# A change to a kernel

A Trainium2 kernel in raw Bass. Each change is traced through the code before it is run; then its result is given, and at the end why.

## The inputs

The reference program's inputs, by name, type and shape:

~~~text
x: float32 [32, 64, 256]
ctx_2048: float32 [32, 64, 256]
mask_1xSxS2_ff0: float32 [1, 64, 64]
L0_attn_Wq: float32 [256, 256]
L0_attn_Wk: float32 [256, 128]
L0_attn_Wv: float32 [256, 128]
L0_attn_Wo: float32 [256, 256]
L0_attn_lam_q1: float32 [8]
L0_attn_lam_k1: float32 [8]
L0_attn_lam_q2: float32 [8]
L0_attn_lam_k2: float32 [8]
L0_attn_g: float32 [16]
L0_xattn_W: float32 [64, 64]
L0_ffn_select_weight: float32 [8, 256, 8]
L0_ffn_select_mean_diff: float32 [8, 256]
L0_ffn_imp_center: float32 [8]
L0_ffn_imp_slope: float32 [8]
L0_ffn_lora_update: float32 [8, 256, 8]
L0_ffn_lora_degen: float32 [8, 256, 8]
L0_ffn_bias_w: float32 [8, 256]
L0_ffn_debias_w: float32 [8, 256]
L1_attn_A_log: float32 [32]
L1_attn_D: float32 [32]
L1_attn_B_w: float32 [64, 256]
L1_attn_B_b: float32 [64]
L1_attn_C_w: float32 [64, 256]
L1_attn_C_b: float32 [64]
L1_attn_dt_w: float32 [32, 256]
L1_attn_dt_b: float32 [32]
L1_attn_out_w: float32 [256, 256]
L1_attn_out_b: float32 [256]
L1_xattn_Wq: float32 [256, 2048]
L1_xattn_bq: float32 [2048]
L1_xattn_Wk: float32 [256, 512]
L1_xattn_bk: float32 [512]
L1_xattn_Wv: float32 [256, 512]
L1_xattn_bv: float32 [512]
L1_xattn_Wo: float32 [2048, 256]
L1_xattn_qn_w: float32 [128]
L1_xattn_kn_w: float32 [128]
L1_ffn_Wg: float32 [8, 256, 256]
L1_ffn_Wu: float32 [8, 256, 256]
L1_ffn_Wd: float32 [8, 256, 256]
L1_ffn_Ga: float32 [2, 256, 64]
L1_ffn_Gb: float32 [2, 64, 256]
L1_ffn_Ua: float32 [2, 256, 64]
L1_ffn_Ub: float32 [2, 64, 256]
L1_ffn_Da: float32 [2, 256, 64]
L1_ffn_Db: float32 [2, 64, 256]
L1_ffn_Wr: float32 [256, 8]
L1_ffn_temperature: float32 [1]
~~~

## The kernel

This version passes the check below. Parts that the changes do not touch are left out, as marked.

~~~python
import math
from contextlib import ExitStack
import numpy as np
import concourse.bass as bass
from concourse import mybir
F32 = mybir.dt.float32
F32R = mybir.dt.float32r
BF16 = mybir.dt.bfloat16
ALU = mybir.AluOpType
ACT = mybir.ActivationFunctionType
AX = mybir.AxisListType
P = 128
BATCH, SEQ, E = 32, 64, 256
TILES = BATCH * SEQ // P
# ... lines 15 to 41 left out
class RowNorm:
    def __init__(self, core, stage, scope, count=TILES):
        nc = core.nc
        sb = lambda name, shape: scope.enter_context(nc.sbuf_tensor(f"{stage}_{name}", shape, F32))
        self.core, self.count = core, count
# ... lines 47 to 72 left out
    def normalise(self, out, t):
        return self.core.nc.vector.tensor_scalar(
            out, self.core.x[:, t, :], self.mean[:, bass.ts(t, 1)], self.rstd[:, bass.ts(t, 1)],
            ALU.subtract, ALU.mult)
# ... lines 77 to 79 left out
        self.core = core
# ... lines 81 to 87 left out
        core = self.core
# ... lines 89 to 92 left out
        core = self.core
# ... lines 94 to 131 left out
def differential_attention(core, stacks):
    nc, dram, ps, ident = core.nc, core.dram, core.psum, core.ident
    with ExitStack() as scope:
        sb = lambda name, shape, dt=F32: scope.enter_context(nc.sbuf_tensor(f"da_{name}", shape, dt))
        sem = lambda name: core.sem(f"da_{name}")
        first_rows, ln = FirstRows(core), RowNorm(core, "da", scope)
# ... lines 138 to 148 left out
        xn, xT = sb("xn", [P, E]), sb("xT", [P, E])
# ... lines 150 to 196 left out
        def started(t, first):
            return not isinstance(t, int) or t >= first
        def at(t, turn):
            return isinstance(t, int) and t == turn
# ... lines 201 to 237 left out
        def _(pool):
# ... lines 239 to 262 left out
            def turn(t, valid):
# ... lines 264 to 284 left out
                for k in range(2):
                    if at(t, NORM_TURN + 2 + k):
# ... lines 287 to 291 left out
        def _(act):
            act.preload_act_table_set(EXP_LN)
            ln.on_scalar(act)
            def turn(t, valid):
                if isinstance(t, int) and t == -2:
# ... lines 297 to 331 left out
                if valid(t + 3):
                    act.wait_ge(xT_psum, t + 4)
                    nc.scalar.copy(xT[:], ps[:, 3, 0:E]).then_inc(xT_ready, 1)
                if valid(t + 1):
                    exponentials(1)
                if valid(t + 1):
                    if at(t, -1):
                        act.wait_ge(context_loaded, 16 * TILES // RING)
                    nc.scalar.copy(k_parts[:, t + 1, 0], context[:, t + 1]).then_inc(k_highs, 1)
                if at(t, NORM_TURN):
                    first_ln.on_scalar(act)
                if at(t, NORM_TURN + 1):
# ... lines 344 to 348 left out
        def _(dve):
            first_rows.on_vector(dve)
            ln.on_vector(dve)
            nc.vector.memset(rms_eps[:], RMS_EPS)
            dve.wait_ge(ln.ready, 1)
# ... lines 354 to 359 left out
            pair = lambda a: a.rearrange("p (g h) -> p g h", h=2)
            quad = lambda a: a.rearrange("p (g h d) -> p g h d", h=2, d=D_DV)
            spread = lambda a: pair(a)[:, :, :, None].to_broadcast([P, D_HEADS // 2, 2, D_DV])
# ... lines 363 to 374 left out
            def turn(t, valid):
# ... lines 376 to 387 left out
                if at(t, NORM_TURN + 1):
# ... lines 389 to 391 left out
                    for n in range(RING):
                        first_ln.normalise(q_rows[:, n], n).then_inc(q_rows_ready, 1)
                if valid(t + 3):
                    if started(t, -2):
                        dve.wait_ge(xT_psum, t + 3)
                    ln.normalise(xn[:], t + 3).then_inc(xn_ready, 1)
# ... lines 398 to 421 left out
                if valid(t):
                    dve.wait_ge(heads_rows, t + 1)
                    for r in range(2):
                        nc.vector.reciprocal(pair(inv[:, r]), sums[r]).then_inc(inv_ready, 1)
                    dve.wait_ge(inv_ready, 2 * t + 2)
                    if isinstance(t, int) and t == 0:
# ... lines 428 to 439 left out
                if at(t, NORM_TURN):
                    dve.wait_ge(stats_done, RING)
                    first_ln.on_vector(dve)
                if isinstance(t, int) and t == -3:
                    lambda_dots()
                if isinstance(t, int) and t == -1:
# ... lines 446 to 449 left out
        def _(pe):
            pe.wait_ge(first_rows.ident_loaded, 16)
            def turn(t, valid):
                def score(r):
                    banks = (2 + 2 * r, 3 + 2 * r)
                    for bank in banks:
                        nc.tensor.matmul(ps[:, bank, :], ident_bf[:], causal[:], start=True, stop=False, skip_group_check=True)
                    for b in range(2):
                        for half, bank in enumerate(banks):
                            rows = slice(64 * half, 64 * half + 64)
                            done = nc.tensor.matmul(
                                ps[64 * b:64 * b + 64, bank, :], rot[rows, r * P + 64 * b:r * P + 64 * b + 64],
                                keys[rows, :, 64 * b:64 * b + 64], start=False, stop=True, skip_group_check=True)
                    done.then_inc(scored[r], 1)
# ... lines 464 to 471 left out
                if valid(t + 1):
# ... lines 473 to 477 left out
                    score(0)
# ... lines 479 to 482 left out
                if valid(t + 1):
# ... lines 484 to 487 left out
                    score(1)
# ... lines 489 to 531 left out
                if valid(t + 3):
# ... lines 533 to 535 left out
                    elif valid(t + 2):
                        pe.wait_ge(rot_parts, t + 3)
                    if isinstance(t, int) and t == -3:
                        pe.wait_ge(loaded, LOADS)
                        pe.wait_ge(wo_scaled, KC)
                    for m in range(6):
                        for c in range(KC):
                            nc.tensor.matmul(ps[:, 4 + m // 3, (m % 3) * P:(m % 3 + 1) * P], w_qk[:, c, m * P:(m + 1) * P],
                                             xT[:, c * P:(c + 1) * P], start=(c == 0), stop=(c == KC - 1))
                    for c in range(KC):
                        done = nc.tensor.matmul(ps[:, 4, 3 * P:4 * P], xT[:, c * P:(c + 1) * P], w_v[:, c],
# ... lines 547 to 549 left out
def feature_attention(core, stacks):
    nc, dram, ps, ident = core.nc, core.dram, core.psum, core.ident
    with ExitStack() as scope:
        sb = lambda name, shape, dt=F32: scope.enter_context(nc.sbuf_tensor(f"fa_{name}", shape, dt))
        sem = lambda name: core.sem(f"fa_{name}")
        ln = RowNorm(core, "fa", scope)
# ... lines 556 to 598 left out
        def started(t, first):
            return not isinstance(t, int) or t >= first
# ... lines 601 to 635 left out
        def _(dve):
# ... lines 637 to 651 left out
            def turn(t, ring, rounds, valid):
                if isinstance(t, int) and t == 0:
                    dve.wait_ge(ln.ready, 1)
                    nc.vector.tensor_scalar(ln.rstd[:], ln.rstd[:], C_HD ** -0.5, None, ALU.mult).then_inc(scaled_rstd, 1)
                    dve.wait_ge(scaled_rstd, 1)
                if valid(t + 3) and started(t, 1):
                    dve.wait_ge(split_done, t)
                    ln.normalise(rows[:], t + 3).then_inc(rows_ready, 1)
                for b in range(2):
                    for g in range(4):
# ... lines 662 to 664 left out
                        if isinstance(t, int) and t == -1 and (b, g) == (1, 1):
                            ln.on_vector(dve)
# ... lines 667 to 676 left out
        def _(act):
# ... lines 678 to 698 left out
            def turn(t, ring, rounds, valid):
# ... lines 700 to 734 left out
                if valid(t + 1):
                    if isinstance(t, int) and t == -1:
                        act.wait_ge(cleared_values, 2)
                    values_of(t + 1, ring(1))
                if isinstance(t, int) and t == -1:
                    ln.on_scalar(act)
# ... lines 741 to 744 left out
        def _(pool):
# ... lines 746 to 768 left out
            def turn(t, ring, rounds, valid):
                if valid(t + 3) and started(t, 1):
                    split(t + 3, ring(3))
                if isinstance(t, int) and t == -1:
# ... lines 773 to 785 left out
        def _(pe):
            def score_for_max(tile, slot, round, b, h):
                if (b, h) == (0, 0) and started(tile, RING):
                    pe.wait_ge(stacked[slot], LOADS * round)
                if not isinstance(tile, int) or 8 * b + h >= 2 or tile:
# ... lines 791 to 795 left out
            def score(t, slot, b, g):
                if g == 0:
                    pe.wait_ge(max_stacked[b], 16 * t + 16)
                if not isinstance(t, int) or 8 * t + 4 * b + g >= 2:
                    pe.wait_ge(exp_done, 8 * t + (4 * b + g - 1))
                for h in range(2):
                    for k in range(2):
                        done = nc.tensor.matmul(ps[:, 2 + 2 * (g % 2) + h, k * E:(k + 1) * E],
                                                k_stack[0:STACK_ROWS, slot, b, 2 * g + h, k * P:(k + 1) * P],
                                                q_stack[0:STACK_ROWS, slot, b, 2 * g + h, :], start=True, stop=True)
                done.then_inc(scored, 1)
# ... lines 807 to 831 left out
            def turn(t, ring, rounds, valid):
                def heads(b, g):
                    if valid(t + 1):
                        score_for_max(t + 1, ring(1), rounds(1), b, 2 * g)
                    if valid(t):
                        score(t, ring(0), b, g)
# ... lines 838 to 870 left out
                if valid(t + 1):
                    if isinstance(t, int) and t == -1:
# ... lines 873 to 875 left out
                    elif valid(t):
# ... lines 877 to 889 left out
F_N, F_S, F_H = 8, 8, 8
F_SEL, F_UPD = F_N * F_S, F_N * F_H
F_IN = F_SEL + F_N + F_UPD
# ... lines 893 to 898 left out
LEVELS = SEQ.bit_length() - 1
S_GROUP = 4
S_GROUPS = TILES // S_GROUP
HALF = TILES // 2
class GroupNorm(RowNorm):
    def __init__(self, core, stage, scope):
        super().__init__(core, stage, scope)
        self.offset = scope.enter_context(core.nc.sbuf_tensor(f"{stage}_ln_offset", [P, TILES], F32))
        self.eps_set, self.offsets = core.sem(f"{stage}_ln_eps_set"), core.sem(f"{stage}_ln_offsets")
    def moments_of(self, dve, g):
        nc, of = self.core.nc, slice(g * S_GROUP, (g + 1) * S_GROUP)
# ... lines 910 to 918 left out
    def rstd_of(self, act, g):
        nc, of = self.core.nc, slice(g * S_GROUP, (g + 1) * S_GROUP)
        act.wait_ge(self.var_ready, g + 1)
        nc.scalar.activation(self.log_var[:, of], self.var[:, of], ACT.Ln, bias=self.eps[:]).then_inc(self.log_ready, 1)
        act.wait_ge(self.log_ready, g + 1)
        nc.scalar.activation(self.rstd[:, of], self.log_var[:, of], ACT.Exp, scale=-0.5).then_inc(self.ready, 1)
# ... lines 925 to 929 left out
def selected_state_space(core, staged, w_q_high, w_q_low):
    nc, dram, ps, ident = core.nc, core.dram, core.psum, core.ident
    with ExitStack() as scope:
        sb = lambda name, shape, dt=F32: scope.enter_context(nc.sbuf_tensor(f"fs_{name}", shape, dt))
        sem = lambda name: core.sem(f"fs_{name}")
        lnf, ln = GroupNorm(core, "fs_f", scope), GroupNorm(core, "fs_s", scope)
        w_in = sb("w_in", [P, KC, F_IN])
# ... lines 937 to 940 left out
        shift_parts, shift = sb("shift_parts", [P, KC, F_IN]), sb("shift", [P, F_IN])
        raw, dist, gate, hot = (sb(name, [P, HALF, F_N]) for name in ("raw", "dist", "gate", "hot"))
        length, best, pick, keep, move = (sb(name, [P, TILES]) for name in ("length", "best", "pick", "keep", "move"))
        chosen = sb("chosen", [P, 2, S_GROUP, F_ROWS])
        chosenT = sb("chosenT", [F_ROWS, 2, S_GROUP * P])
# ... lines 946 to 952 left out
        xT = sb("xT", [P, 2, KC, S_GROUP * P])
        b_rows, c_rows = sb("b_rows", [S_STATE, 2, S_GROUP * P]), sb("c_rows", [S_STATE, 2, S_GROUP * P])
        dt, dt_tail, dA = (sb(name, [P, TILES, S_HEADS]) for name in ("dt", "dt_tail", "dA"))
        scoresT = sb("scoresT", [P, TILES, P])
        same, same_dot = sb("same", [P, S_GROUP, P]), sb("same_dot", [P, TILES])
# ... lines 958 to 963 left out
        proj = work[:, 0:TILES * F_IN].rearrange("p (t f) -> p t f", t=TILES)
        squares = work[:, TILES * F_IN:TILES * F_IN + HALF * F_SEL].rearrange("p (t f) -> p t f", t=HALF)
# ... lines 966 to 968 left out
        xn_by_dve, xn_by_act, xT_psum, xT_ready, f_projected, proj_ready = (
            sem(n) for n in ("xn_by_dve", "xn_by_act", "xT_psum", "xT_ready", "f_projected", "proj_ready"))
# ... lines 971 to 975 left out
        xn_kept_ready, projected, bc_ready, dt_raw, scored, scores_ready = (
            sem(n) for n in ("xn_kept_ready", "projected", "bc_ready", "dt_raw", "scored", "scores_ready"))
# ... lines 978 to 980 left out
        inputs_ready, own_ready, biased, level_ready, level_psum, outputs_ready, sums_ready, y_psum, yT_ready, out_psum, x_ready, stats_done = (
            sem(n) for n in ("inputs_ready", "own_ready", "biased", "level_ready", "level_psum", "outputs_ready", "sums_ready",
                             "y_psum", "yT_ready", "out_psum", "x_ready", "stats_done"))
        F_LOADS, WEIGHT_LOADS, LOADS = 6 * 16, 4 * 16, 6 * 16
        Q_PIECE, Q_PIECES = 512, KC * Q_COLS // 512
        w_q_high_flat, w_q_low_flat = (half[:].rearrange("p c q -> p (c q)") for half in (w_q_high, w_q_low))
        by_head = lambda a: a.rearrange("p (h d) -> p h d", d=S_HD)
        by_update = lambda a, width: a.rearrange("p (n s) -> p n s", s=width)
        XT_BANK, F_BANK, DT_BANK, BACK_BANK, SPANS_BANK, TURNED_BANK, SCORES_BANK, SHIFT_BANK = 0, 2, 3, 4, 4, 6, 6, 7
# ... lines 990 to 995 stand in the diff
        def pipeline(eng, turn, before):
            first = 3
            rounds = (TILES - before - first) // 2
            exists = lambda k: 0 <= k < TILES
            for t in range(-before, first):
                turn(t, lambda d: (t + d) % 2, exists)
            with eng.Fori(0, rounds) as i:
                for r in range(2):
# ... lines 1004 to 1006 left out
        def started(t, first):
            return not isinstance(t, int) or t >= first
        block = scope.enter_context(nc.Block())
        @block.sync
        def _(sp):
            for out, src in ((w_in[:], chunked(dram["ff_w_in"])), (debias[:], chunked(dram["ff_debias"])), (w_back[0:F_ROWS], dram["ff_w_back"]),
# ... lines 1013 to 1026 left out
        def _(pool):
            nc.gpsimd.memset(chosen[:], 0.0).then_inc(zeroed, 1)
            pool.wait_ge(zeroed, 1)
            def choose(g):
# ... lines 1031 to 1033 left out
                local = slice(g % 2 * S_GROUP, (g % 2 + 1) * S_GROUP)
                nc.gpsimd.tensor_tensor(chosen[:, g % 2, :, 0:F_UPD].rearrange("p t (n s) -> p t n s", s=F_H),
                                        proj[:, of_group(g), F_UPD_AT:].rearrange("p t (n s) -> p t n s", s=F_H),
                                        hot[:, local, :, None].to_broadcast([P, S_GROUP, F_N, F_H]), ALU.mult).then_inc(chosen_ready, 1)
                nc.gpsimd.tensor_copy(chosen[:, g % 2, :, F_UPD:F_MOVE], hot[:, local]).then_inc(chosen_ready, 1)
                nc.gpsimd.tensor_copy(chosen[:, g % 2, :, F_MOVE], move[:, of_group(g)]).then_inc(chosen_ready, 1)
            def add_bias(g):
                pool.wait_ge(xn_kept_ready, S_GROUP * (g + 1))
                pool.wait_ge(moved_stats, S_GROUP * (g + 1))
# ... lines 1043 to 1055 left out
            for g in range(S_GROUPS):
                add_bias(g)
            def turn(t, place, valid):
                if isinstance(t, int) and t == 0:
                    split_queries(0, 2)
                if valid(t + 2):
                    if isinstance(t, int) and t + 2 in (0, S_GROUP):
                        pool.wait_ge(decay_dt_ready, S_GROUPS if t + 2 else 1)
# ... lines 1064 to 1068 left out
                if valid(t + 1):
                    if isinstance(t, int) and t + 1 in (0, 3):
                        pool.wait_ge(own_done, S_GROUPS if t + 1 else 1)
                    if started(t, 1):
                        pool.wait_ge(y_psum, t)
                    nc.gpsimd.tensor_tensor(by_head(own_rows[:, place(1)]), by_head(xn_kept[:, t + 1, :]), per_head(own[:, t + 1, :]),
                                            ALU.mult).then_inc(own_ready, 1)
            pipeline(pool, turn, 2)
            split_queries(2, Q_PIECES)
# ... lines 1078 to 1085 stand in the diff
                if u >= 2:
                    if u - 2 < S_GROUPS:
                        act.wait_ge(f_projected, 2 * (u - 2) + 2)
                    else:
                        act.wait_ge(projected, u - 2 - S_GROUPS + 1)
                for c in range(KC):
                    act.wait_ge(xT_psum, KC * u + c + 1)
                    nc.scalar.copy(xT[:, u % 2, c], ps[:, XT_BANK + c, :]).then_inc(xT_ready, 1)
            def squared(h):
                act.wait_ge(proj_ready, 4 * (h + 1))
                if h:
                    act.wait_ge(gate_step, GATE_STEPS)
                nc.scalar.activation(squares, proj[:, h * HALF:(h + 1) * HALF, 0:F_SEL], ACT.Square).then_inc(squares_ready, 1)
            def gate_exponentials(h):
                act.wait_ge(z_ready, h + 1)
                nc.scalar.activation(gate[:], raw[:], ACT.Exp).then_inc(gate_exp, 1)
            def keep_turned(g):
                act.wait_ge(turned, g + 1)
                if g >= 2:
                    act.wait_ge(back, 2 * (g - 2) + 2)
                nc.scalar.copy(chosenT[:, g % 2], ps[0:F_ROWS, TURNED_BANK, :]).then_inc(chosenT_ready, 1)
            def normalise(g):
                act.wait_ge(ln.offsets, g + 1)
                for t in tiles_of(g):
                    ln.normalise_on_scalar(xn_kept[:, t, :], t).then_inc(xn_kept_ready, 1)
# ... lines 1111 to 1116 left out
            def softplus_tail(g):
                act.wait_ge(soft_abs, g + 1)
                nc.scalar.activation(dt_tail[:, of_group(g)], dt_tail[:, of_group(g)], ACT.Exp, scale=-1.0).then_inc(tail_exp, 1)
                act.wait_ge(tail_exp, g + 1)
                nc.scalar.activation(dt_tail[:, of_group(g)], dt_tail[:, of_group(g)], ACT.Ln, bias=1.0).then_inc(tail_log, 1)
            def keep_scores(g):
                act.wait_ge(scored, g + 1)
                nc.scalar.copy(scoresT[:, of_group(g)].rearrange("p t q -> p (t q)"), ps[:, SCORES_BANK, :]).then_inc(scores_ready, 1)
            def decays(g):
                act.wait_ge(spans_psum, g + 1)
                for k in range(2):
                    levels = slice(k * LEVELS // 2, (k + 1) * LEVELS // 2)
                    nc.scalar.activation(decay[:, of_group(g), levels].rearrange("p t m h -> p m t h"),
                                         ps[:, SPANS_BANK + k, 0:LEVELS // 2 * P].rearrange("p (m t h) -> p m t h", m=LEVELS // 2, t=S_GROUP),
                                         ACT.Exp).then_inc(decay_ready, 1)
            def query_highs(first, last):
                for k in range(first, last):
                    columns = slice(2 * k * Q_PIECE, 2 * (k + 1) * Q_PIECE)
                    nc.scalar.copy(w_q_high_flat[:, columns], staged[:, columns]).then_inc(w_q_highs, 1)
            act.wait_ge(lnf.var_ready, 1)
# ... lines 1137 to 1189 stand in the diff
                if valid(t):
                    act.wait_ge(y_psum, t + 1)
                    nc.scalar.copy(yT[:, place(0)], ps[:, 6, 0:E]).then_inc(yT_ready, 1)
            pipeline(act, turn, 2)
        @block.vector
        def _(dve):
            def rows_for_update(g):
                for t in tiles_of(g):
                    lnf.normalise(xn_kept[:, t, :], t).then_inc(xn_by_dve, 1)
            def shift_terms():
                dve.wait_ge(f_loaded, F_LOADS)
                for c in range(KC):
                    mean = w_in[:, c, F_MEAN:F_MEAN + F_N]
                    nc.vector.tensor_tensor(by_update(shift_parts[:, c, 0:F_SEL], F_S), by_update(w_in[:, c, 0:F_SEL], F_S),
                                            mean[:, :, None].to_broadcast([P, F_N, F_S]), ALU.mult).then_inc(shift_step, 1)
                    nc.vector.scalar_tensor_tensor(shift_parts[:, c, F_MEAN:F_MEAN + F_N], mean, 0.5, mean, ALU.mult, ALU.mult).then_inc(shift_step, 1)
                    nc.vector.tensor_tensor(by_update(shift_parts[:, c, F_UPD_AT:], F_H), by_update(w_in[:, c, F_UPD_AT:], F_H),
                                            debias[:, c, :, None].to_broadcast([P, F_N, F_H]), ALU.mult).then_inc(shift_step, 1)
            def shifted(g):
                if g == 0:
                    dve.wait_ge(shift_ready, 1)
# ... lines 1211 to 1217 stand in the diff
                dve.wait_ge(length_step, 1)
                nc.vector.scalar_tensor_tensor(length[:], length[:], float(E), lnf.var[:], ALU.mult, ALU.mult).then_inc(length_step, 1)
            def gates(h):
                of = slice(h * HALF, (h + 1) * HALF)
                base = GATE_STEPS * h
                across = lambda a: a[:, of, None].to_broadcast([P, HALF, F_N])
                every = lambda a: a[:, None, :].to_broadcast([P, HALF, F_N])
                dve.wait_ge(proj_ready, 4 * (h + 1))
                dve.wait_ge(length_step, 2)
                nc.vector.scalar_tensor_tensor(dist[:], proj[:, of, F_MEAN:F_MEAN + F_N], -2.0, across(length), ALU.mult, ALU.add).then_inc(gate_step, 1)
# ... lines 1228 to 1250 left out
                nc.vector.tensor_tensor(keep[:, of], keep[:, of], lnf.rstd[:, of], ALU.mult).then_inc(gate_step, 1)
                dve.wait_ge(gate_step, base + 13)
                nc.vector.tensor_reduce(pick[:, of], gate[:], AX.X, ALU.max).then_inc(gate_step, 1)
                nc.vector.scalar_tensor_tensor(move[:, of], lnf.mean[:, of], -1.0, keep[:, of], ALU.mult, ALU.mult).then_inc(moves, 1)
                dve.wait_ge(gate_step, base + 14)
                dve.wait_ge(moves, 3 * h + 1)
                if h:
                    dve.wait_ge(chosen_ready, 6)
                nc.vector.tensor_tensor(hot[:], gate[:], across(pick), ALU.is_equal).then_inc(moves, 1)
                nc.vector.tensor_scalar(keep[:, of], keep[:, of], 1.0, None, ALU.add).then_inc(moves, 1)
                dve.wait_ge(moves, 3 * h + 3)
                nc.vector.tensor_tensor(hot[:], hot[:], across(best), ALU.mult).then_inc(hot_ready, 1)
            def update(g):
                for t in tiles_of(g):
                    dve.wait_ge(back, 2 * g + t % S_GROUP // 2 + 1)
# ... lines 1266 to 1271 stand in the diff
                dve.wait_ge(moved_stats, S_GROUP * (g + 1))
                ln.moments_of(dve, g)
            def offsets(g):
                dve.wait_ge(ln.ready, g + 1)
                ln.offset_of(of_group(g)).then_inc(ln.offsets, 1)
            every = lambda a: a[:, None, :].to_broadcast([P, S_GROUP, S_HEADS])
            def raw_steps(g):
                dve.wait_ge(projected, g + 1)
                nc.vector.tensor_tensor(dt[:, of_group(g)], ps[:, DT_BANK, g * P:(g + 1) * P].rearrange("p (t h) -> p t h", t=S_GROUP),
# ... lines 1281 to 1283 left out
            def soft_steps(g):
                dve.wait_ge(tail_log, g + 1)
                nc.vector.scalar_tensor_tensor(dt[:, of_group(g)], dt[:, of_group(g)], 0.0, dt_tail[:, of_group(g)], ALU.max, ALU.add).then_inc(soft_step, 1)
                dve.wait_ge(soft_step, g + 1)
                dve.wait_ge(rate_ready, 1)
                nc.vector.scalar_tensor_tensor(dA[:, of_group(g)], dt[:, of_group(g)], -1.0, every(rate), ALU.mult, ALU.mult).then_inc(dA_ready, 1)
            def own_terms(g):
                dve.wait_ge(scores_ready, g + 1)
                nc.vector.tensor_tensor(same[:], scoresT[:, of_group(g)], ident[:, None, :].to_broadcast([P, S_GROUP, P]), ALU.mult).then_inc(own_step, 1)
                dve.wait_ge(own_step, 3 * g + 1)
                nc.vector.tensor_reduce(same_dot[:, of_group(g)], same[:], AX.X, ALU.add).then_inc(own_step, 1)
                dve.wait_ge(own_step, 3 * g + 2)
                dve.wait_ge(soft_step, g + 1)
                nc.vector.tensor_tensor(own[:, of_group(g)], dt[:, of_group(g)], same_dot[:, of_group(g), None].to_broadcast([P, S_GROUP, S_HEADS]),
                                        ALU.mult).then_inc(own_step, 1)
                dve.wait_ge(own_step, 3 * g + 3)
                nc.vector.tensor_tensor(own[:, of_group(g)], own[:, of_group(g)], every(skip), ALU.add).then_inc(own_done, 1)
            def decayed_steps(g):
                dve.wait_ge(decay_ready, 2 * g + 2)
# ... lines 1303 to 1308 stand in the diff
            nc.vector.memset(lnf.eps[:], LN_EPS)
            stats = core.row_stats[:]
            nc.vector.tensor_tensor(lnf.sum2[:], stats[:, :, 1], stats[:, :, 4], ALU.add).then_inc(lnf.moments, 1)
            nc.vector.tensor_tensor(lnf.half[:], stats[:, :, 1], stats[:, :, 4], ALU.subtract).then_inc(lnf.moments, 1)
            nc.vector.tensor_tensor(lnf.spread[:], stats[:, :, 2], stats[:, :, 5], ALU.add).then_inc(lnf.moments, 1)
            dve.wait_ge(lnf.moments, 3)
            nc.vector.tensor_scalar(lnf.mean[:], lnf.sum2[:], 0.5, None, ALU.mult).then_inc(lnf.moments, 1)
            nc.vector.scalar_tensor_tensor(lnf.half[:], lnf.half[:], 0.25, lnf.half[:], ALU.mult, ALU.mult).then_inc(lnf.moments, 1)
            dve.wait_ge(lnf.moments, 5)
            nc.vector.scalar_tensor_tensor(lnf.var[:], lnf.spread[:], 1.0 / E, lnf.half[:], ALU.mult, ALU.add).then_inc(lnf.var_ready, 1)
# ... lines 1319 to 1328 stand in the diff
            shifted(2)
# ... lines 1330 to 1359 stand in the diff
                    if started(t, 1):
                        dve.wait_ge(sums_ready, t)
                    dve.wait_ge(level_psum, t + 1)
                    nc.vector.tensor_tensor(outputs.rearrange("p m (h d) -> p m h d", d=S_HD),
                                            ps[:, 3 * place(0):3 * place(0) + 3, :].rearrange("p k (m h d) -> p (k m) h d", m=2, d=S_HD),
                                            decay[:, t, :, :, None].to_broadcast([P, LEVELS, S_HEADS, S_HD]), ALU.mult).then_inc(outputs_ready, 1)
                    dve.wait_ge(outputs_ready, t + 1)
                    nc.vector.tensor_tensor(sums[:, place(0)], outputs[:, 0:LEVELS // 2], outputs[:, LEVELS // 2:], ALU.add).then_inc(sums_ready, 1)
                if valid(t + 2) and started(t, 0):
                    scores_by_level(t + 2, place(2))
# ... lines 1370 to 1372 left out
                    nc.vector.tensor_tensor(core.x[:, t - 1, :], core.x[:, t - 1, :], ps[:, 7, 0:E],
                                            ALU.add).then_inc(x_ready, 1)
                    dve.wait_ge(x_ready, t)
                    nc.vector.bn_stats(core.row_stats[:, t - 1, :], core.x[:, t - 1, :]).then_inc(stats_done, 1)
            pipeline(dve, turn, 2)
            dve.wait_ge(stats_done, TILES)
        @block.tensor
        def _(pe):
            def turn_rows(u):
# ... lines 1382 to 1391 stand in the diff
                    for k in range(S_GROUP):
                        done = nc.tensor.transpose(ps[:, XT_BANK + c, k * P:(k + 1) * P], xn_kept[:, g * S_GROUP + k, c * P:(c + 1) * P], ident[:])
                    done.then_inc(xT_psum, 1)
            def shift_rows():
                pe.wait_ge(shift_step, 1 + 3 * KC)
                for c in range(KC):
                    done = nc.tensor.matmul(ps[:, SHIFT_BANK, 0:F_IN], ones[:], shift_parts[:, c], start=(c == 0), stop=(c == KC - 1))
                done.then_inc(shift_psum, 1)
# ... lines 1400 to 1411 stand in the diff
                pe.wait_ge(chosen_ready, 3 * (g + 1))
                if g >= 1:
                    pe.wait_ge(chosenT_ready, g)
                for u in range(S_GROUP):
                    done = nc.tensor.transpose(ps[0:F_ROWS, TURNED_BANK, u * P:(u + 1) * P], chosen[:, g % 2, u], ident[:])
# ... lines 1417 to 1422 stand in the diff
                    for at in range(2):
                        u = 2 * k + at
                        done = nc.tensor.matmul(ps[:, BACK_BANK + k, at * E:(at + 1) * E], chosenT[:, g % 2, u * P:(u + 1) * P], w_back[0:F_ROWS],
                                                start=True, stop=True)
                    done.then_inc(back, 1)
            def project(g):
                pe.wait_ge(xT_ready, KC * (S_GROUPS + g + 1))
                if g == 0:
                    pe.wait_ge(proj_ready, 2 * S_GROUPS)
# ... lines 1432 to 1435 left out
                for c in range(KC):
                    nc.tensor.matmul(ps[:, bc_bank(g), :], w_bc[:, c], xT[:, g % 2, c], start=(c == 0), stop=(c == KC - 1))
                for u in range(S_GROUP):
                    for c in range(KC):
                        t = g * S_GROUP + u
                        done = nc.tensor.matmul(ps[:, DT_BANK, t * S_HEADS:(t + 1) * S_HEADS], xT[:, g % 2, c, u * P:(u + 1) * P], w_dt[:, c],
                                                start=(c == 0), stop=(c == KC - 1))
                done.then_inc(projected, 1)
            def score(g):
                pe.wait_ge(bc_ready, 2 * (g + 1))
                if g == 0:
                    pe.wait_ge(chosenT_ready, S_GROUPS)
                if g >= 1:
                    pe.wait_ge(scores_ready, g)
                for u in range(S_GROUP):
                    tokens = slice(u * P, (u + 1) * P)
                    done = nc.tensor.matmul(ps[:, SCORES_BANK, tokens], b_rows[:, g % 2, tokens], c_rows[:, g % 2, tokens], start=True, stop=True)
                done.then_inc(scored, 1)
            def span(g):
                pe.wait_ge(dA_ready, g + 1)
                if g == 0:
                    pe.wait_ge(x_moved, TILES)
                if g >= 1:
                    pe.wait_ge(decay_ready, 2 * g)
                for m in range(LEVELS):
                    k, at = SPANS_BANK + m // (LEVELS // 2), m % (LEVELS // 2)
                    done = nc.tensor.matmul(ps[:, k, at * P:(at + 1) * P], spans[:, m], dA[:, of_group(g)].rearrange("p t h -> p (t h)"), start=True, stop=True)
                done.then_inc(spans_psum, 1)
# ... lines 1464 to 1502 stand in the diff
                    pe.wait_ge(inputs_ready, t + 2)
                    if isinstance(t, int) and t == -1:
                        pe.wait_ge(bc_ready, 2 * S_GROUPS)
                    if isinstance(t, int) and t == 0:
                        pe.wait_ge(dt_raw, S_GROUPS)
                        pe.wait_ge(decay_ready, 2 * S_GROUPS)
                    if started(t, 1):
                        pe.wait_ge(outputs_ready, t)
# ... lines 1511 to 1522 left out
                if valid(t):
                    pe.wait_ge(own_ready, t + 1)
                    pe.wait_ge(sums_ready, t + 1)
                    if isinstance(t, int) and t == 0:
                        pe.wait_ge(scores_ready, S_GROUPS)
# ... lines 1528 to 1535 left out
G_HEADS, G_KV, G_HD = 16, 4, 128
# ... lines 1537 to 1541 left out
        done = nc.tensor.matmul(out, lhsT[i], rhs[j], start=start and k == 0, stop=stop and k == 2)
    return done
def grouped_attention(core, raw, w_q_high, w_q_low):
    nc, dram, ps, ident = core.nc, core.dram, core.psum, core.ident
    with ExitStack() as scope:
        sb = lambda name, shape, dt=F32: scope.enter_context(nc.sbuf_tensor(f"ga_{name}", shape, dt))
        sem = lambda name: core.sem(f"ga_{name}")
        ln = RowNorm(core, "ga", scope)
# ... lines 1550 to 1602 left out
        def started(t, first):
            return not isinstance(t, int) or t >= first
# ... lines 1605 to 1623 left out
        def _(pool):
# ... lines 1625 to 1632 left out
            def turn(t, valid):
# ... lines 1634 to 1639 left out
                if isinstance(t, int) and t == -2:
# ... lines 1641 to 1643 left out
                if isinstance(t, int) and t == -2:
# ... lines 1645 to 1648 left out
                if isinstance(t, int) and t == -1:
# ... lines 1650 to 1657 left out
                if isinstance(t, int) and t == -1:
                    pool.wait_ge(w_o_highs, 1)
                    w_o_lows(0, 2)
                if isinstance(t, int) and t == 0:
# ... lines 1662 to 1664 left out
        def _(act):
            ln.on_scalar(act)
# ... lines 1667 to 1686 left out
            def turn(t, valid):
                if isinstance(t, int) and t == -1:
# ... lines 1689 to 1700 left out
                if isinstance(t, int) and t == -1:
# ... lines 1702 to 1733 left out
                if isinstance(t, int) and t == -2:
# ... lines 1735 to 1749 left out
        def _(dve):
            ln.on_vector(dve)
            nc.vector.memset(rms_eps[:], RMS_EPS).then_inc(consts_set, 1)
            dve.wait_ge(ln.ready, 1)
# ... lines 1754 to 1780 left out
            def turn(t, valid):
                if isinstance(t, int) and t == -1:
                    gains()
                if valid(t + 2):
                    ln.normalise(xn[:], t + 2).then_inc(xn_ready, 1)
# ... lines 1786 to 1798 left out
                if isinstance(t, int) and t == -1:
# ... lines 1800 to 1829 left out
                if isinstance(t, int) and t == -1:
# ... lines 1831 to 1842 left out
        def _(pe):
# ... lines 1844 to 1851 left out
            def mix(n, pair):
                bank = 4 if pair else 6
                for j in (2 * pair, 2 * pair + 1):
                    of, columns, at = slice(j * G_HD, (j + 1) * G_HD), slice(j * E, (j + 1) * E), slice((j % 2) * E, (j % 2 + 1) * E)
                    for k, (value, prob) in enumerate(((values_high, probsT_high), (values_low, probsT_high), (values_high, probsT_low))):
                        for b in range(2):
                            half = slice(SEQ * b, SEQ * b + SEQ)
                            done = nc.tensor.matmul(ps[:, bank + b, at], value[half, of], prob[half, columns], start=(k == 0), stop=(k == 2))
# ... lines 1860 to 1874 left out
            def turn(t, valid):
# ... lines 1876 to 1904 left out
                if isinstance(t, int) and t == -1:
# ... lines 1906 to 1919 left out
                if valid(t - 1):
                    if isinstance(t, int) and t == 1 or not isinstance(t, int):
# ... lines 1922 to 1933 left out
                if valid(t + 1):
                    if isinstance(t, int) and t == -1:
# ... lines 1936 to 1970 left out
def mixture(core):
    nc, dram, ps, ident = core.nc, core.dram, core.psum, core.ident
    with ExitStack() as scope:
        sb = lambda name, shape, dt=F32: scope.enter_context(nc.sbuf_tensor(f"mo_{name}", shape, dt))
        sem = lambda name: core.sem(f"mo_{name}")
        ln = RowNorm(core, "mo", scope)
# ... lines 1977 to 1984 left out
        xn, xT = sb("xn", [P, 4, 2, E]), sb("xT", [P, 4, KC, 2 * P])
# ... lines 1986 to 2035 left out
        def _(pool):
            def x_low(p):
                pool.wait_ge(xT_highs, p + 1)
                pool.wait_ge(xT_ready, p + 1)
                nc.gpsimd.tensor_tensor(xT_low[:, p], xT[:, p % 4], xT_high[:, p].bitcast(F32), ALU.subtract).then_inc(xT_lows, 1)
# ... lines 2041 to 2058 left out
        def _(act):
            ln.on_scalar(act)
            def keep_xT(p):
                act.wait_ge(xT_psum, p + 1)
                if p >= 4:
                    act.wait_ge(routed, p - 3)
                    act.wait_ge(xT_lows, p - 3)
                nc.scalar.copy(xT[:, p % 4].rearrange("p c t -> p (c t)"), ps[:, TURN_BANK + p % 2, :]).then_inc(xT_ready, 1)
# ... lines 2067 to 2083 left out
            keep_xT(0)
            weight_high(0, GATE)
            weight_high(0, UP)
            keep_xT(1)
            weight_high(0, DOWN)
            act.preload_act_table_set("silu_and_others")
            for s in range(STEPS):
# ... lines 2091 to 2097 left out
                if s < 3:
                    keep_xT(2 * s + 2)
                    keep_xT(2 * s + 3)
# ... lines 2101 to 2121 left out
        def _(dve):
            across = lambda a: a[:, :, None].to_broadcast([P, TILES, M_EXPERTS])
            every = lambda a: a[:, None, :].to_broadcast([P, TILES, M_EXPERTS])
            def normalise(p):
                if p >= 4:
                    dve.wait_ge(xT_psum, p - 3)
                for u in range(2):
                    ln.normalise(xn[:, p % 4, u], 2 * p + u).then_inc(xn_ready, 1)
# ... lines 2130 to 2246 left out
            ln.on_vector(dve)
            dve.wait_ge(ln.ready, 1)
            normalise(0)
            normalise(1)
            x_high(0)
            first_low(GATE)
            normalise(2)
            first_low(UP)
            normalise(3)
            x_high(1)
            first_low(DOWN)
            for s in range(STEPS):
# ... lines 2259 to 2268 left out
                if s < 2:
                    normalise(2 * s + 4)
                    normalise(2 * s + 5)
# ... lines 2272 to 2277 left out
        def _(pe):
# ... lines 2279 to 2288 left out
            def route_x(p):
# ... lines 2290 to 2292 left out
                for u in range(2):
                    t = 2 * p + u
                    for c in range(KC):
                        done = nc.tensor.matmul(ps[:, LOGITS_BANK, t * M_EXPERTS:(t + 1) * M_EXPERTS], xT[:, p % 4, c, u * P:(u + 1) * P],
# ... lines 2297 to 2310 left out
            def widen(s):
# ... lines 2312 to 2316 left out
                elif p == 0:
# ... lines 2318 to 2375 left out
        core = Core(nc, ctx, dram)
# ... lines 2377 to 2471 left out
~~~

## The check

Each version is built for the chip and then run in the instruction-level simulator with its race detector on. The run must end, and the outputs must be finite and agree with the reference within bounds. A version can fail by a data race, a semaphore race, a deadlock, NaN or inf, wrong values, a read of memory that it has not written, or a refusal by the build. The simulator fills memory that was never written with NaN and refuses most reads of bytes that still belong to an earlier tile. The race detector takes semaphore waits and drains, with what follows from them, as order. Queue order serves between TensorE's matmuls and transposes, except in the row-tile case below; on another engine it does not order a compute instruction's write after an earlier compute instruction's read, whatever the distance. It also counts as data races, when nothing orders them, two engines on one PSUM bank and 32-partition quadrant, reads included; two matmuls from different row tiles of one tiling mode into one bank and quadrant; and two Pool instructions in which different Q7 cores both read or both write the same 16 partitions, the cores being counted from each operand's start partition. A wait on an engine's compute instruction covers its earlier compute instructions. Most reads of SBUF or PSUM bytes last written under another tensor's name are refused, padding included.

## Change 1, to the kernel above

~~~diff
--- before.py
+++ after.py
@@ -990,6 +990,8 @@
         of_group = lambda g: slice(g * S_GROUP, (g + 1) * S_GROUP)
         tiles_of = lambda g: range(g * S_GROUP, (g + 1) * S_GROUP)
         GATE_STEPS = 14
+        def update_bank(g):
+            return F_BANK + g % 2 * 2
         def bc_bank(g):
             return 2 if g % 2 == 0 else 7
         per_head = lambda a: a[:, :, None].to_broadcast([P, S_HEADS, S_HD])
@@ -1078,8 +1080,7 @@
         @block.scalar
         def _(act):
             def rows_for_update(g):
-                if g == 1:
-                    act.wait_ge(lnf.offsets, 1)
+                act.wait_ge(lnf.offsets, 1)
                 for t in tiles_of(g):
                     lnf.normalise_on_scalar(xn_kept[:, t, :], t).then_inc(xn_by_act, 1)
             def keep_xT(u):
@@ -1137,53 +1138,52 @@
             nc.scalar.activation(lnf.log_var[:], lnf.var[:], ACT.Ln, bias=lnf.eps[:]).then_inc(lnf.log_ready, 1)
             act.wait_ge(lnf.log_ready, 1)
             nc.scalar.activation(lnf.rstd[:], lnf.log_var[:], ACT.Exp, scale=-0.5).then_inc(lnf.ready, 1)
-            rows_for_update(1)
             keep_xT(0)
+            rows_for_update(2)
             keep_xT(1)
             act.wait_ge(shift_psum, 1)
             nc.scalar.copy(shift[:], ps[:, SHIFT_BANK, 0:F_IN]).then_inc(shift_ready, 1)
-            rows_for_update(3)
             keep_xT(2)
             squared(0)
             keep_xT(3)
             gate_exponentials(0)
             squared(1)
             keep_turned(0)
+            gate_exponentials(1)
             keep_turned(1)
-            gate_exponentials(1)
+            keep_turned(2)
             ln.rstd_of(act, 0)
             normalise(0)
+            keep_turned(3)
+            ln.rstd_of(act, 1)
             act.wait_ge(weights_loaded, WEIGHT_LOADS)
             keep_xT(4)
+            normalise(1)
+            ln.rstd_of(act, 2)
             biased_bc(0)
-            keep_turned(2)
-            ln.rstd_of(act, 1)
+            keep_xT(5)
+            normalise(2)
             act.wait_ge(loaded, LOADS)
             nc.scalar.activation(rate[:], rate[:], ACT.Exp).then_inc(rate_ready, 1)
             softplus_tail(0)
-            normalise(1)
-            keep_turned(3)
-            keep_xT(5)
+            ln.rstd_of(act, 3)
+            normalise(3)
+            keep_scores(0)
             biased_bc(1)
-            keep_scores(0)
-            ln.rstd_of(act, 2)
+            keep_xT(6)
             softplus_tail(1)
-            normalise(2)
             decays(0)
-            keep_xT(6)
             biased_bc(2)
-            ln.rstd_of(act, 3)
-            keep_scores(1)
-            normalise(3)
+            keep_xT(7)
             softplus_tail(2)
             decays(1)
-            keep_xT(7)
+            keep_scores(1)
+            softplus_tail(3)
             biased_bc(3)
+            decays(2)
             keep_scores(2)
-            softplus_tail(3)
-            decays(2)
+            decays(3)
             keep_scores(3)
-            decays(3)
             act.wait_ge(next_weights, 16)
             query_highs(0, Q_PIECES // 2)
             def turn(t, place, valid):
@@ -1211,7 +1211,7 @@
                 for k in range(2):
                     dve.wait_ge(f_projected, 2 * g + k + 1)
                     pair = slice(g * S_GROUP + 2 * k, g * S_GROUP + 2 * k + 2)
-                    nc.vector.tensor_tensor(proj[:, pair], ps[:, F_BANK + k, 0:2 * F_IN].rearrange("p (t f) -> p t f", t=2),
+                    nc.vector.tensor_tensor(proj[:, pair], ps[:, update_bank(g) + k, 0:2 * F_IN].rearrange("p (t f) -> p t f", t=2),
                                             shift[:, None, :].to_broadcast([P, 2, F_IN]), ALU.subtract).then_inc(proj_ready, 1)
             def lengths():
                 nc.vector.tensor_tensor(length[:], lnf.rstd[:], lnf.rstd[:], ALU.mult).then_inc(length_step, 1)
@@ -1266,6 +1266,7 @@
                     at = t % 2 * E
                     nc.vector.scalar_tensor_tensor(core.x[:, t, :], core.x[:, t, :], keep[:, t:t + 1], ps[:, BACK_BANK + t % S_GROUP // 2, at:at + E],
                                                    ALU.mult, ALU.add).then_inc(x_moved, 1)
+            def new_moments(g):
                 for t in tiles_of(g):
                     dve.wait_ge(x_moved, t + 1)
                     nc.vector.bn_stats(core.row_stats[:, t, :], core.x[:, t, :]).then_inc(moved_stats, 1)
@@ -1303,6 +1304,8 @@
                 nc.vector.tensor_tensor(decay_dt[:, of_group(g)], decay[:, of_group(g)],
                                         dt[:, of_group(g), None, :].to_broadcast([P, S_GROUP, LEVELS, S_HEADS]), ALU.mult).then_inc(decay_dt_ready, 1)
             def scores_by_level(t, place):
+                if isinstance(t, int):
+                    dve.wait_ge(scores_ready, t // S_GROUP + 1)
                 nc.vector.tensor_tensor(level_scores[:, place], pairs[:], scoresT[:, t, None, :].to_broadcast([P, LEVELS, P]),
                                         ALU.mult).then_inc(level_ready, 1)
             nc.vector.memset(ln.eps[:], LN_EPS).then_inc(ln.eps_set, 1)
@@ -1319,10 +1322,11 @@
             nc.vector.memset(ones[:], 1.0).then_inc(shift_step, 1)
             dve.wait_ge(lnf.ready, 1)
             rows_for_update(0)
+            rows_for_update(1)
             lnf.offset_of(slice(0, TILES)).then_inc(lnf.offsets, 1)
+            shift_terms()
+            rows_for_update(3)
             lengths()
-            shift_terms()
-            rows_for_update(2)
             shifted(0)
             shifted(1)
             gates(0)
@@ -1330,30 +1334,34 @@
             shifted(3)
             gates(1)
             update(0)
+            new_moments(0)
+            update(1)
             offsets(0)
-            update(1)
+            new_moments(1)
+            update(2)
+            offsets(1)
+            new_moments(2)
+            update(3)
+            offsets(2)
+            new_moments(3)
             raw_steps(0)
-            offsets(1)
-            update(2)
+            offsets(3)
             soft_steps(0)
             raw_steps(1)
-            offsets(2)
-            update(3)
+            scores_by_level(0, 0)
+            soft_steps(1)
             decayed_steps(0)
-            soft_steps(1)
+            scores_by_level(1, 1)
             raw_steps(2)
-            offsets(3)
             own_terms(0)
+            soft_steps(2)
             decayed_steps(1)
-            soft_steps(2)
-            scores_by_level(0, 0)
             raw_steps(3)
+            soft_steps(3)
             own_terms(1)
-            scores_by_level(1, 1)
-            soft_steps(3)
             decayed_steps(2)
+            decayed_steps(3)
             own_terms(2)
-            decayed_steps(3)
             own_terms(3)
             def turn(t, place, valid):
                 if valid(t):
@@ -1382,10 +1390,10 @@
                 g = u % S_GROUPS
                 if u >= S_GROUPS:
                     pe.wait_ge(xn_kept_ready, S_GROUP * (g + 1))
-                elif g % 2 == 0:
-                    pe.wait_ge(xn_by_dve, S_GROUP * (g // 2 + 1))
+                elif g == 2:
+                    pe.wait_ge(xn_by_act, S_GROUP)
                 else:
-                    pe.wait_ge(xn_by_act, S_GROUP * (g // 2 + 1))
+                    pe.wait_ge(xn_by_dve, S_GROUP * (g + 1 if g < 2 else g))
                 for c in range(KC):
                     if u >= 1:
                         pe.wait_ge(xT_ready, KC * (u - 1) + c + 1)
@@ -1400,12 +1408,12 @@
             def project_update(g):
                 pe.wait_ge(xT_ready, KC * (g + 1))
                 for k in range(2):
-                    if g >= 1:
-                        pe.wait_ge(proj_ready, 2 * (g - 1) + k + 1)
+                    if g >= 2:
+                        pe.wait_ge(proj_ready, 2 * (g - 2) + k + 1)
                     for at in range(2):
                         u = 2 * k + at
                         for c in range(KC):
-                            done = nc.tensor.matmul(ps[:, F_BANK + k, at * F_IN:(at + 1) * F_IN], xT[:, g % 2, c, u * P:(u + 1) * P], w_in[:, c],
+                            done = nc.tensor.matmul(ps[:, update_bank(g) + k, at * F_IN:(at + 1) * F_IN], xT[:, g % 2, c, u * P:(u + 1) * P], w_in[:, c],
                                                     start=(c == 0), stop=(c == KC - 1))
                     done.then_inc(f_projected, 1)
             def turn_chosen(g):
@@ -1417,6 +1425,8 @@
                 done.then_inc(turned, 1)
             def back_rows(g):
                 pe.wait_ge(chosenT_ready, g + 1)
+                if g == 0:
+                    pe.wait_ge(proj_ready, 2 * S_GROUPS)
                 for k in range(2):
                     if g >= 1:
                         pe.wait_ge(x_moved, S_GROUP * (g - 1) + 2 * (k + 1))
@@ -1464,39 +1474,39 @@
             turn_rows(0)
             turn_rows(1)
             pe.wait_ge(f_loaded, F_LOADS)
+            project_update(0)
             shift_rows()
-            project_update(0)
+            project_update(1)
             turn_rows(2)
-            project_update(1)
+            project_update(2)
             turn_rows(3)
-            project_update(2)
             project_update(3)
             turn_chosen(0)
             back_rows(0)
             turn_chosen(1)
             back_rows(1)
+            turn_chosen(2)
+            back_rows(2)
             turn_rows(4)
+            turn_chosen(3)
             pe.wait_ge(weights_loaded, WEIGHT_LOADS)
             project(0)
-            turn_chosen(2)
-            back_rows(2)
+            back_rows(3)
             turn_rows(5)
-            turn_chosen(3)
+            score(0)
             project(1)
-            back_rows(3)
-            score(0)
+            turn_rows(6)
             pe.wait_ge(loaded, LOADS)
             span(0)
-            turn_rows(6)
             project(2)
+            turn_rows(7)
+            span(1)
             score(1)
-            span(1)
-            turn_rows(7)
             project(3)
+            span(2)
             score(2)
-            span(2)
+            span(3)
             score(3)
-            span(3)
             def turn(t, place, valid):
                 if valid(t + 1):
                     pe.wait_ge(level_ready, t + 2)
~~~

### Trace

1. The hunks, in order.
   - `update_bank(g)` gives banks 2,3 for even g and 4,5 for odd g.
   - ACT `rows_for_update` always waits `lnf.offsets`.
   - The ACT schedule is rewritten: ACT makes only update group 2, and the turned, normalise, score and decay work moves.
   - `shifted` reads `update_bank(g) + k`.
   - `update` is split into `update` and `new_moments`.
   - `scores_by_level` gains a wait on `scores_ready` for integer t.
   - The DVE schedule is rewritten: DVE makes groups 0, 1, 3, and score products 0 and 1 move earlier.
   - `turn_rows` takes new `xn_by_act`/`xn_by_dve` counts.
   - `project_update` uses the new banks and waits two groups back.
   - `back_rows(0)` waits `proj_ready` 8.
   - The PE schedule is rewritten.

2. Row counts. DVE runs groups 0, 1, 3, so `xn_by_dve` reaches 4, 8, 12. `S_GROUP * (g + 1 if g < 2 else g)` gives 4, 8 and, for g=3, 12. ACT runs group 2 only, and PE waits `xn_by_act` 4. ACT's `lnf.offsets` 1 comes from `offset_of`, after DVE groups 0 and 1 and behind no PE step. The counts match.

3. Do the update banks collide? Group 0 writes banks 2,3 and group 1 writes 4,5. Group 2 waits `proj_ready` 1 then 2, DVE's reads of group 0. Group 3 waits 3 then 4, the reads of group 1. `back_rows(0)` then overwrites 4,5, last read by `shifted(3)`; `proj_ready` 8 covers that. `project(0)` writes banks 2 and 3 after the same count. `span(0)` reuses 4,5 after `x_moved` 16. Each PE write is behind the DVE read of its bank.

4. Slots of `xT`. `keep_xT(2)` needs `f_projected` 2, `keep_xT(3)` needs 4, `keep_xT(4)` needs 6, `keep_xT(5)` needs 8. `keep_xT(6)` waits `projected` 1 and `keep_xT(7)` waits 2. In banks 0,1 each transpose waits for the preceding group's copy through `xT_ready`. Both reuses are closed.

5. Early deadlock check.
   - PE turns rows 0 and 1, projects 0, then `shift_rows` needs `shift_step` 7: one for `ones` and six from `shift_terms`, which waits only for loads.
   - `project_update(1)` needs `xT_ready` 4, and `keep_xT(1)` precedes the shift copy on ACT.
   - `project_update(2)` needs `proj_ready` 2: DVE `shifted(0)` after `shift_ready`, which ACT gives before `keep_xT(2)`.
   - ACT `squared(0)` wants `proj_ready` 4, satisfied by update groups 0 and 1 alone. `keep_xT(3)` follows and does not depend on the gates.
   - `squared(1)` wants `proj_ready` 8; group 3 is projected after `keep_xT(3)`.

   This part moves.

6. Is `keep_turned(0)` before `gate_exponentials(1)` circular? It needs `turned` 1, from choose(0), fed by `gates(0)`, not `gates(1)`. `back_rows(0)` needs `shifted(3)`, which precedes `gates(1)` on DVE. `gates(1)` wants `chosen_ready` 6, which needs no second-half gate. The lines in which Pool's `choose` waits are left out and unchanged. No cycle shows.

7. Middle of the schedule.
   - `keep_turned(2)` needs `back` 2 and `turned` 3. PE reaches `turn_chosen(2)` after `back_rows(1)`, which wants `x_moved` 2 and 4 from `update(0)`.
   - `offsets(0)` needs `ln.ready` 1; ACT gets there after `keep_turned(2)`. `var_ready` 1 comes from `new_moments(0)`, earlier on DVE.
   - `back_rows(2)` wants `x_moved` 8 from `update(1)`, before `offsets(0)`.
   - `turn_rows(4)` wants `xn_kept_ready` 4: `normalise(0)`, ahead of `keep_turned(3)`.
   - `offsets(1)` needs `rstd_of(1)`; its `var_ready` 2 comes before `update(2)`.
   - `normalise(1)` then `rstd_of(2)` need `offsets(1)` and `new_moments(2)`, in that order on DVE.
   - `back_rows(3)` needs `x_moved` 12 from `update(2)`; `update(3)` needs `back` 8; `offsets(2)` has `ln.ready` 3.
   - `softplus_tail(0)` before `rstd_of(3)` is safe because `raw_steps(0)` precedes `offsets(3)`.

8. Late part.
   - `scores_by_level(0, 0)` waits `scores_ready` 1. `keep_scores(0)` follows `normalise(3)`, which needs `offsets(3)`, earlier on DVE; `score(0)` needs `bc_ready` 2 and `chosenT_ready` 4, both already given.
   - `softplus_tail(1)` needs `raw_steps(1)`, before that score product. `decayed_steps(0)` needs `span(0)`, fed by `soft_steps(0)`.
   - `raw_steps(2)` needs `project(2)`, whose `xT_ready` 14 is `keep_xT(6)`.
   - `soft_steps(2)` needs tail 3, after `keep_xT(7)`; `turn_rows(7)` wants `xn_kept_ready` 16.
   - `raw_steps(3)` needs `project(3)`, after `score(1)`; `keep_scores(1)` is not behind it.
   - `decayed_steps(3)` needs `decays(3)`, after `keep_scores(2)`; `span(3)` wants `dA_ready` 4 and `decay_ready` 6. `score(3)` ends with `scores_ready` 3 and `bc_ready` 8.

   Everything advances.

9. Can `project(1)` write bank 3 while DVE reads it in `raw_steps(0)`? The Trainium skill on PSUM says any two engines on one bank and quadrant must be kept apart, even at other columns. The lines of `project` between `proj_ready` and the matmuls are left out; `dt_raw` exists for that read. If they wait `dt_raw` g, the new order meets it: `raw_steps(0)` needs nothing from `project(1)`, and steps 1 and 2 likewise precede projects 2 and 3. The printed lines show no conflict made by the reorder.

10. SBUF reuse. `normalise(g)` overwrites `xn_kept` of update group g; `keep_xT(g)` on ACT already waited for that group's transposes. `rows_for_update(2)` on ACT reads `core.x`, which `update(2)` writes; `xn_by_act` to PE to `back` to DVE orders it, and DVE's own groups close the same way. `normalise` reads the moved `core.x` after `ln.offsets`. Pool's `add_bias` waits `xn_kept_ready` and `moved_stats`, both in group order. `bn_stats` overwrites `row_stats` after DVE waited `lnf.moments` 3, so the old readers are done.

11. Do the early score products read `pairs` before it is loaded? `soft_steps(0)` precedes them and waits `rate_ready`, which ACT increments after `loaded`. `scoresT` of tiles 0 and 1 is covered by the new `scores_ready` 1. For integer t the products of tiles 2, 3 and 4 wait 1, 1, 2; by then `own_terms(3)` has waited 4. Slots 0 and 1 are first uses. The DVE skill page warns that same-engine reads need a semaphore; `own_terms`, `soft_steps` and `new_moments` keep theirs, with cumulative counts in unchanged group order.

12. Hand-over to the loop. PE at t=-1 waits `bc_ready` 8, and at t=0 `dt_raw` 4, `decay_ready` 8 and `scores_ready` 4, so swapping `keep_scores(3)` and `decays(3)` leaves no bank open. Every test closed. The riskiest new access is `back_rows(0)` writing banks 4,5 after update group 3; `pe.wait_ge(proj_ready, 2 * S_GROUPS)` closes it. The remaining doubt lies in unprinted waits, so a pass is forecast.

Verdict before the run: it passes the check (chance of passing: 85 in 100).

### Result

The version passed the check. It also gave the right result on a Trainium2 chip.

## Why change 1 passed

A near version failed with a data race:

~~~text
RaceCondition: Single-core race (core 0)
READ(fs_scoresT) without proper synchronization with prior op WRITE(fs_scoresT) which is Activation instruction #656, but this READ is only synchronized with Activation instructions through #651.
Prior Instruction I-7265 : ACT TensorCopy wait:S[fs_scored]>=1 out=[dt.float32@fs_scoresT_set:[[2048, 128], [1, 512]]] in=[dt.float32@psum_set+3072:[[4096, 128], [1, 512]]]  update:S[fs_scores_ready]++1
[cut]
~~~

From that version to this one:

~~~diff
--- before.py
+++ after.py
@@ -1305,4 +1305,6 @@
                                         dt[:, of_group(g), None, :].to_broadcast([P, S_GROUP, LEVELS, S_HEADS]), ALU.mult).then_inc(decay_dt_ready, 1)
             def scores_by_level(t, place):
+                if isinstance(t, int):
+                    dve.wait_ge(scores_ready, t // S_GROUP + 1)
                 nc.vector.tensor_tensor(level_scores[:, place], pairs[:], scoresT[:, t, None, :].to_broadcast([P, LEVELS, P]),
                                         ALU.mult).then_inc(level_ready, 1)
~~~

The change could most easily have broken at `scores_by_level(0, 0)`. Before it, DVE ran `own_terms(0)` first, and that function's `dve.wait_ge(scores_ready, g + 1)` covered the read of `scoresT`. The new order puts the level product before `own_terms(0)`. Of DVE's printed waits before it, the one that reaches furthest along ACT's queue is then `ln.ready` 4, in `offsets(3)`; the later waits in `soft_steps(0)`, for `tail_log` 1 and `rate_ready` 1, name ACT instructions that come before `rstd_of(3)`. The added `dve.wait_ge(scores_ready, t // S_GROUP + 1)` asks for 1 and restores the order.

The near version lacks only those two lines. Its message names the ACT copy with `wait:S[fs_scored]>=1` from `psum_set+3072`. That is 6 × 512, bank 6, so the copy is `keep_scores(0)`. The reader is not named; it is likely `scores_by_level(0, 0)`. The numbers agree: #651 is likely the Exp of `rstd_of(3)`, followed by four `normalise(3)` instructions and then the copy, #656.

The rule comes from the message and the check: a read on one engine of another's write needs a wait that reaches that write. The Trainium skill says the same, that engines synchronize only through semaphores. The update banks hold too: group g waits for `proj_ready` of group g − 2, and `back_rows(0)` waits for 8. The near version on a chip: not run.

The trace in hindsight. The deciding work is in steps 8 and 11. Step 8 shows that the new `scores_ready` 1 can be met without a cycle, and step 11 that it covers `scoresT` for tiles 0 and 1, the read the near version left open. Step 12 named `back_rows(0)` as the riskiest access; the run shows that the `scores_ready` wait was also load-bearing. Steps 6, 7 and 9 rest in part on left-out lines (the waits of Pool's `choose`, the increment of `soft_abs`, and the use of `dt_raw` in `project`). Step 11 assumes that `loaded` covers `pairs`. The pass settles these doubts for the simulator; the chip's right result shows no harm from them in its run.

To carry over. When a reader on one engine moves ahead of a neighbour whose semaphore wait used to cover it, find which of the remaining waits reaches furthest along the writer's engine and check that it reaches the write.
